# A change to a kernel

A Trainium2 kernel in raw Bass. Each change is traced through the code before it is run; then its result is given, and at the end why.

## The inputs

From the reference program:

~~~python
kernel_name = 'mk_adj_preln_d2_adj_r2_905e27'
~~~

The reference program's inputs, by name, type and shape:

~~~text
x: float32 [3327, 256]
adj: float32 [3327, 3327]
L0_gnn_W: float32 [256, 256]
L0_gnn_b: float32 [256]
L1_gnn_W1: float32 [256, 64]
L1_gnn_W2: float32 [64, 64]
L1_gnn_W3: float32 [256, 64]
L1_gnn_U1: float32 [2, 256, 256]
L1_gnn_U2: float32 [2, 256, 256]
L1_gnn_U3: float32 [2, 256, 256]
L1_gnn_gamma: float32 [256]
L1_gnn_beta: float32 [256]
~~~

## The kernel

This version passes the check below. Parts that the changes do not touch are left out, as marked.

~~~python
import concourse.bass as bass
from concourse import mybir
from contextlib import ExitStack
FP32 = mybir.dt.float32
BF16 = mybir.dt.bfloat16
FP16 = mybir.dt.float16
I32 = mybir.dt.int32
ALU = mybir.AluOpType
ACT = mybir.ActivationFunctionType
AX = mybir.AxisListType
P = 128
N = 3327
D = 256
DA = 64
DC = D // P
NT = (N + P - 1) // P
NP = NT * P
TAIL = N - (NT - 1) * P
EPS = 1e-5
NUCLEUS = 0.9
DMA = 16
BITS = float(1 << 23)
FIRST_T = (0.67657238, 1.78427799)
FIRST_MEAN = (-0.63995741, -0.94682075)
FIRST = (24.118, -122.116)
MEAN_LEAST = -30.0
UNDER_LEAST = 0x3A831000
EVALS = (2, 3)
EVALS_SCALAR = (0, 1)
LATE_AT = (2, 2)
AIM = (9.1, 7.7)
POWER = 1.62
SCALAR_POWER = 1.032
SCALAR_AIM = 0.03
SETTLED = 19.2
CEILING = 1.0001
CLIMB = (1.01, 1.02, 1.05, 1.3, 3.0)
WAYS = 10
WAY = -(-N // WAYS)
PICKS = 24
TAKE = 3.0e38
MARGIN = 10.0
TRIES = 4.0
OVER = 1.000001
HALVES = ((0, NT // 2), (NT // 2, NT))
CHUNK = 1024
LOGIT_CHUNKS = [(c, min(CHUNK, NP - c)) for c in range(0, NP, CHUNK)]
NL = len(LOGIT_CHUNKS)
LOGITS_EARLY = list(range(min(2, NL)))
LOGITS_LATE = list(range(min(2, NL), NL))
FLIP_ADJ = 8
ADJ_GROUPS = [(k, min(FLIP_ADJ, NT - k)) for k in range(0, NT, FLIP_ADJ)]
NA = len(ADJ_GROUPS)
FLIP_P = 4
P_GROUPS = [(k, min(FLIP_P, NT - k)) for k in range(0, NT, FLIP_P)]
NG = len(P_GROUPS)
def graph_layers(nc, x, adj, w0, b0, w1, w2, w3, u1, u2, u3, gamma, beta, out):
    ctx = ExitStack()
    with ctx:
        def sb(name, shape, dt=FP32):
            return ctx.enter_context(nc.sbuf_tensor(name, shape, dt))
        def sem(name):
            return ctx.enter_context(nc.semaphore(name))
        s_dram = nc.dram_tensor("s_scratch", [NT, P, NP], BF16, kind="Internal").ap()
        x1_dram = nc.dram_tensor("x1_scratch", [P, NT * D], FP32, kind="Internal").ap()
        xa_dram = nc.dram_tensor("xa_scratch", [NT, P, D], FP32, kind="Internal").ap()
        q_dram = nc.dram_tensor("q_scratch", [2, NT, DA, P], FP32, kind="Internal").ap()
        y_dram = nc.dram_tensor("y_scratch", [NT, P, D], FP32, kind="Internal").ap()
        xcur = sb("xcur", [P, NT, D])
        parts = sb("parts", [P, NT, 2, D], FP16)
        both = sb("both", [P, NT, 2, 2 * D], FP16)
        k_t = sb("k_t", [P, NP])
        y_all = parts[:, :, :, :].rearrange("p t a d -> p (t a d)").bitcast(FP32).rearrange("p (t d) -> p t d", t=NT)
        x1_all = both[:, 0:NT // 2, :, :].rearrange("p t a d -> p (t a d)").bitcast(FP32).rearrange(
            "p (t d) -> p t d", t=NT)
# ... lines 76 to 78 left out
        window = sb("window", [P, NP + 8])
# ... lines 80 to 87 left out
        q_tile = [sb(f"q_tile{b}", [P, P]) for b in range(2)]
        ht = [sb(f"ht{b}", [P, D]) for b in range(2)]
        xfb = sb("xfb", [P, 2 * D])
        turned = sb("turned", [P, (3 * DC + 1) * P])
        xfbt = turned[:, 0:2 * DC * P].rearrange("p (c i) -> p c i", c=2 * DC)
        xt = turned[:, 2 * DC * P:3 * DC * P].rearrange("p (c i) -> p c i", c=DC)
        unused = turned[:, :].bitcast(mybir.dt.uint8)[:, 0:N]
        y_tile = sb("y_tile", [P, D])
        y_in = y_tile
        qraw = sb("qraw", [DA, P])
        w0_sb = probs_t[:, 0:DC * D].rearrange("p (c n) -> p c n", c=DC)
        b0_sb = probs_t[:, DC * D:(DC + 1) * D]
        w1_sb = sb("w1_sb", [P, DC, DA])
        w3_sb = sb("w3_sb", [P, DC, 2, DA])
        w2_sb = sb("w2_sb", [DA, 2, DA])
        u_sb = sb("u_sb", [P, 3, DC, D])
        gamma_sb = u_sb[:, 0, 0, :]
        beta_sb = u_sb[:, 0, 1, :]
        ident = sb("ident", [P, P])
        ones_bf = sb("ones_bf", [P, 1], BF16)
        stats = sb("stats", [P, NT, 6])
        mean = sb("mean", [P, NT])
        var = sb("var", [P, NT])
        rstd = sb("rstd", [P, NT])
        row_n = sb("row_n", [P, NT])
        col_n = sb("col_n", [P, NT])
        deg_inv = sb("deg_inv", [P, NT])
# ... lines 115 to 131 left out
        bias = acts[:, 1:2]
# ... lines 133 to 147 left out
        which = sb("which", [P, 4], I32)
# ... lines 149 to 154 left out
        k_sum = cells[:, 1:2]
# ... lines 156 to 158 left out
        rest = sb("rest", [P, WAYS * 8])
# ... lines 160 to 187 left out
        bank = [ctx.enter_context(nc.psum_tensor(f"bank{i}", [P, 512], FP32)) for i in range(4)]
        lg = [ctx.enter_context(nc.psum_tensor(f"lg{i}", [P, CHUNK], FP32)) for i in range(2)]
        flip_ps = bank[0:2]
        pv_ps = bank[2]
        s_ps = bank[3]
# ... lines 193 to 201 left out
        x_pad = sem("x_pad")
        consts_ready = sem("consts_ready")
        var_ready = sem("var_ready")
        std_ready = sem("std_ready")
        h_ready = sem("h_ready")
        h_made = sem("h_made")
        high_made = sem("high_made")
        cols_done = sem("cols_done")
        x1_ready = sem("x1_ready")
        second_ready = sem("second_ready")
        y_norm = sem("y_norm")
        conv_done = sem("conv_done")
        conv_turned = sem("conv_turned")
        conv_turned_out = sem("conv_turned_out")
        proj_done = sem("proj_done")
        s_made = sem("s_made")
        tile_ready = sem("tile_ready")
        first_x = sem("first_x")
        first_qk_step = sem("first_qk_step")
        nat_in = [sem(f"nat_in_{n}") for n in range(2)]
        s_stored = [sem(f"s_stored_{n}") for n in range(2)]
        adj_flipped = sem("adj_flipped")
        adj_moved_v = sem("adj_moved_v")
        adj_moved_s = sem("adj_moved_s")
        conv_out = sem("conv_out")
        proj_out = sem("proj_out")
        first_turned = sem("first_turned")
        first_qk_out = sem("first_qk_out")
        logits_ready = [sem(f"logits_ready_{n}") for n in range(2)]
        logits_copied = [sem(f"logits_copied_{n}") for n in range(2)]
        expo_ready = [sem(f"expo_ready_{n}") for n in range(2)]
        probs_ready = [sem(f"probs_ready_{n}") for n in range(2)]
        p_moved = [sem(f"p_moved_{n}") for n in range(2)]
        pv_done = [sem(f"pv_done_{n}") for n in range(2)]
        x_turned = [sem(f"x_turned_{n}") for n in range(2)]
        x_t_ready = [sem(f"x_t_ready_{n}") for n in range(2)]
        qk_step = [sem(f"qk_step_{n}") for n in range(2)]
# ... lines 239 to 244 left out
        q_stored = [sem(f"q_stored_{n}") for n in range(2)]
# ... lines 246 to 253 left out
        y_done = [sem(f"y_done_{n}") for n in range(2)]
        qk_out = [sem(f"qk_out_{n}") for n in range(2)]
        free_slots = [
            *[(s_stored[n], DMA) for n in range(2)],
            (adj_flipped, 8),
            (adj_moved_v, 1),
            (adj_moved_s, 1),
            (conv_out, 1),
            (proj_out, 1),
            (first_turned, 2),
            (first_qk_out, 2),
            *[(xa_stored[n][b], DMA) for n in range(2) for b in range(2)],
            *[(y_stored[n], DMA) for n in range(2)],
            *[(q_stored[n], DMA) for n in range(2)],
            *[(s_done[n], 2) for n in range(2)],
            *[(fb_ready[n], 1) for n in range(2)],
            *[(fb_turned[n], 1) for n in range(2)],
            *[(lo_ready[n], 1) for n in range(2)],
            *[(logits_used[n], 2) for n in range(2)],
            *[(p_flipped[n], 1) for n in range(2)],
            *[(xa_ready[n], 2) for n in range(2)],
            *[(y_out[n], 1) for n in range(2)],
            *[(y_done[n], 1) for n in range(2)],
            *[(qk_out[n], 2) for n in range(2)],
        ]
        V, A, G, T = nc.vector, nc.scalar, nc.gpsimd, nc.tensor
        def tiles_loop(eng, body):
            with eng.Fori(0, NT // 2 - 1) as i:
                for b in range(2):
                    body(i * 2 + b, i, b)
            for b in range(2):
                body(NT - 2 + b, NT // 2 - 1, b)
        def is_last(t):
            return isinstance(t, int) and t == NT - 1
        def tile3(buf, t):
            return buf[:, t, :] if isinstance(t, int) else buf[:, bass.ds(t, 1), :].rearrange("p a d -> p (a d)")
        def tile4(buf, t, part):
            if isinstance(t, int):
                return buf[:, t, part, :]
            return buf[:, bass.ds(t, 1), part:part + 1, :].rearrange("p a q d -> p (a q d)")
        def dram_tile(buf, t):
            return buf[t] if isinstance(t, int) else buf[bass.ds(t, 1)].rearrange("a p n -> (a p) n")
        def flat(ap):
            return ap.rearrange("p a b -> p (a b)")
        block = ctx.enter_context(nc.Block())
        @block.sync
        def _(sp):
            def spread(v):
                return v.rearrange("(a n) -> a n", a=1).broadcast_to([P, D])
            sp.wait_ge(x_pad, 1)
            sp.dma_start(xcur[:, 0:NT - 1, :], x[0:(NT - 1) * P, :].rearrange("(t p) d -> p t d", p=P)).then_inc(x_in, DMA)
            sp.dma_start(xcur[0:TAIL, NT - 1, :], x[(NT - 1) * P:N, :]).then_inc(x_in, DMA)
            sp.dma_start(w0_sb[:, :, :], w0.rearrange("(c p) n -> p c n", p=P)).then_inc(weights_in, DMA)
            sp.dma_start(b0_sb[:, :], spread(b0)).then_inc(weights_in, DMA)
            sp.dma_start(w1_sb[:, :, :], w1.rearrange("(c p) n -> p c n", p=P)).then_inc(weights_in, DMA)
            for j in range(2):
                sp.dma_start(w3_sb[:, :, j, :], w3.rearrange("(c p) n -> p c n", p=P)).then_inc(weights_in, DMA)
                sp.dma_start(w2_sb[:, j, :], w2).then_inc(weights_in, DMA)
            def load_u(s):
                for j, u in enumerate((u1, u2, u3)):
                    sp.dma_start(u_sb[:, j, :, :], u[s].rearrange("(c p) n -> p c n", p=P)).then_inc(u_in[s], DMA)
            load_u(0)
            def store_s(t, m, b):
                sp.wait_ge(s_made, t + 1)
                sp.dma_start(dram_tile(s_dram, t), flat(s_tile[b][:, :, :])).then_inc(s_stored[b], DMA)
            tiles_loop(sp, store_s)
            sp.wait_ge(x1_ready, 1)
            sp.dma_start(x1_dram, flat(x1_all)).then_inc(x1_stored, DMA)
            for b in range(2):
                sp.wait_ge(s_stored[b], DMA * (NT // 2 + 1))
            for s in range(2):
                def load_q(t, b):
                    sp.dma_start(q_tile[b][DA * s:DA * (s + 1), :], dram_tile(q_dram[s], t)).then_inc(q_in[s][b], DMA)
                sp.wait_ge(q_stored[s], DMA * (NT + 1))
                for t in range(2):
                    load_q(t, t)
                def load_s(t, b):
                    sp.wait_ge(s_done[s], t + 1)
                    sp.dma_start(flat(s_tile[b][:, :, :]), dram_tile(s_dram, t)).then_inc(s_in[s][b], DMA)
                load_s(0, 0)
                def load(t, m, b):
                    if not (isinstance(t, int) and t >= NT - 2):
                        sp.wait_ge(logits_ready[s], (t + 1) * NL)
# ... lines 337 to 345 left out
                if s == 0:
# ... lines 347 to 349 left out
                    sp.wait_ge(y_done[0], NT + 1)
                    sp.dma_start(xcur[:, :, :], xa_dram.rearrange("t p d -> p t d")).then_inc(xa_in, DMA)
                    load_u(1)
            sp.wait_ge(y_done[1], NT + 1)
            sp.dma_start(flat(xcur[:, :, :]), x1_dram).then_inc(x1_in, DMA)
            sp.dma_start(gamma_sb, spread(gamma)).then_inc(x1_in, DMA)
            sp.dma_start(beta_sb, spread(beta)).then_inc(x1_in, DMA)
            for half, (t0, t1) in enumerate(((HALVES[0]), (HALVES[1][0], NT - 1))):
                sp.wait_ge(y_norm, half + 1)
                sp.dma_start(out[t0 * P:t1 * P, :].rearrange("(t p) d -> p t d", p=P), xcur[:, t0:t1, :]).then_inc(out_done, DMA)
            sp.dma_start(out[(NT - 1) * P:N, :], xcur[0:TAIL, NT - 1, :]).then_inc(out_done, DMA)
            sp.wait_ge(out_done, DMA * 3)
        @block.gpsimd
        def _(pool):
            for m in (ident, ident_bf):
                G.memset(m[:, :], 0.0)
            pool.drain()
            for m in (ident, ident_bf):
                G.affine_select(out=m[:, :], in_=m[:, :], compare_op=ALU.not_equal, fill=1.0, base=0,
                                pattern=[[-1, P]], channel_multiplier=1)
            G.memset(ones_bf[:, :], 1.0)
            G.memset(zeros_bf[:, :], 0.0)
            G.memset(ceiling[:, :], CEILING)
            for rank in range(8):
                G.memset(ranks[:, rank:rank + 1], float(rank))
            for slot, (of_t, of_one, way) in enumerate(((0.0, 0.0, -1.0), (0.9, 0.0, 1.0), (0.0, CEILING, 1.0), (-0.1035, 0.0, -1.0))):
                G.memset(ends_t[:, slot:slot + 1], of_t)
                G.memset(ends_c[:, slot:slot + 1], of_one)
                G.memset(sides[:, slot:slot + 1], way)
            G.memset(odd[:, :], 0.0)
            for b in range(2):
                G.memset(natural[b][:, N:NP], 0.0)
            G.memset(window[:, N:NP], 0.0)
            G.memset(window[:, NP:NP + 8], -1.0)
            pool.drain()
            pool.nop().then_inc(consts_ready, 1)
            def load_adj(t, m, b):
                pool.wait_ge(adj_flipped, (t - 1) * NA + 8)
                pool.wait_ge(x_in, DMA * 2)
                if is_last(t):
                    G.memset(natural[b][:, :], 0.0)
                    pool.drain()
                    pool.dma_start(natural[b][0:TAIL, 0:N], adj[(NT - 1) * P:N, :]).then_inc(nat_in[b], DMA)
                else:
                    pool.dma_start(natural[b][:, 0:N], adj[bass.ds(t * P, P), :]).then_inc(nat_in[b], DMA)
            tiles_loop(pool, load_adj)
            pool.wait_ge(x1_stored, DMA)
            def low_parts(t, m, b):
                pool.wait_ge(fb_ready[0], t + 2)
                G.tensor_tensor(tile4(both, t, 1), xfb[:, :], tile4(both, t, 0), ALU.subtract).then_inc(lo_ready[0], 1)
            tiles_loop(pool, low_parts)
        @block.scalar
        def _(act):
            act.wait_ge(var_ready, 1)
            A.activation(rstd[:, :], var[:, :], ACT.Sqrt).then_inc(std_ready, 1)
            for half, (t0, t1) in enumerate(HALVES):
                act.wait_ge(h_made, half + 1)
                A.activation(parts[:, t0:t1, 0, :], x1_all[:, t0:t1, :], ACT.Copy).then_inc(high_made, 1)
            def convolve(t, m, b):
                act.wait_ge(s_stored[b], DMA * (m + 1))
                for g, (k0, n) in enumerate(ADJ_GROUPS):
                    if g % 2:
                        act.wait_ge(adj_flipped, t * NA + g + 9)
                        A.activation(flat(s_tile[b][:, k0:k0 + n, :]), flip_ps[1][:, :].bitcast(BF16)[:, 0:n * P],
                                          ACT.Copy).then_inc(adj_moved_s, 1)
                act.wait_ge(conv_done, t + 1)
                A.activation(y_tile[:, :], s_ps[:, 0:D], ACT.Copy)
                A.activation(row_n[:, bass.ds(t, 1)], s_ps[:, D:D + 1], ACT.Copy).then_inc(conv_out, 1)
                act.wait_ge(conv_turned, t + 1)
                A.activation(flat(xt[:, :, :]), pv_ps[:, 0:D], ACT.Copy).then_inc(conv_turned_out, 1)
            tiles_loop(act, convolve)
            act.wait_ge(var_ready, 2)
            A.activation(rstd[:, :], var[:, :], ACT.Sqrt).then_inc(std_ready, 1)
            def query_key(t, half, steps, outs):
                raw_query_key(t, half, steps, outs)
                second_query(t, half, steps, outs)
            def raw_query_key(t, half, steps, outs):
                r0, r1 = DA * half, DA * (half + 1)
                act.wait_ge(steps, t * 2 + 1)
                A.activation(qraw[:, :], flip_ps[0][0:DA, 0:P], ACT.Copy)
                A.activation(k_t[r0:r1, bass.ds(t * P, P)], flip_ps[0][r0:r1, P:2 * P], ACT.Copy).then_inc(outs, 1)
            def second_query(t, half, steps, outs):
                r0, r1 = DA * half, DA * (half + 1)
                act.wait_ge(steps, t * 2 + 2)
                act.wait_ge(q_stored[half], DMA * (t + 1))
                A.activation(q_stage[r0:r1, :], flip_ps[0][r0:r1, 2 * P:3 * P], ACT.Copy).then_inc(outs, 1)
                act.wait_ge(outs, t * 2 + 4)
                act.dma_start(dram_tile(q_dram[half], t), q_stage[r0:r1, :]).then_inc(q_stored[half], DMA)
            def first_query_key(t, m, b):
                act.wait_ge(first_turned, t + 3)
                A.activation(flat(xt[:, :, :]), pv_ps[:, D:2 * D], ACT.Copy).then_inc(first_x, 1)
                query_key(t, 0, first_qk_step, first_qk_out)
            tiles_loop(act, first_query_key)
            act.wait_ge(second_ready, 1)
            act.wait_ge(x1_stored, DMA)
            for s in range(2):
                act.drain()
                r0, r1 = DA * s, DA * (s + 1)
                def exponentials(t, b):
                    act.wait_ge(logits_copied[s], t + 1)
                    A.activation(expo[b][:, 0:N], expo[b][:, 0:N], ACT.Exp, bias=neg_max[b],
                                 accum_out=total[b])
                    act.drain()
                    A.activation(first[:, :], total[b].bitcast(I32), ACT.Copy, scale=FIRST_T[s], bias=FIRST[s] * BITS)
                    A.activation(slack[b], total[b], ACT.Copy, scale=1.0 - NUCLEUS)
                    A.activation(target[b], total[b], ACT.Copy, scale=NUCLEUS)
# ... lines 456 to 464 left out
                def refine(b, r):
                    if r >= EVALS_SCALAR[s]:
                        return
                    A.activation(unused, expo[b][:, 0:N], ACT.Sign, scale=-1.0, bias=first_cut[b], accum_out=signs[:, :])
                    act.drain()
                    A.activation(unused, expo[b][:, 0:N], ACT.Relu, scale=-1.0, bias=first_cut[b], accum_out=lack[:, :])
                    A.activation(neg_count[:, :], signs[:, :], ACT.Copy, scale=-0.5, bias=-N / 2.0 - 0.25)
                    act.drain()
                    A.activation(side[:, :], neg_count[:, :], ACT.Identity, scale=first_cut[b], bias=lack[:, :])
                    act.drain()
                    A.activation(step_by[:, :], side[:, :].bitcast(I32), ACT.Identity, scale=-SCALAR_POWER, bias=bias[:, :])
                    act.drain()
                    last = A.activation(first_cut[b].bitcast(I32), first_cut[b].bitcast(I32), ACT.Identity, bias=step_by[:, :])
                    if r == EVALS_SCALAR[s] - 1:
                        last.then_inc(expo_ready[s], 1)
                    else:
                        act.drain()
                def diffused(t):
                    act.wait_ge(s_done[s], t + 3)
                    act.wait_ge(fb_turned[s], t + 1)
                    if s == 0:
                        act.wait_ge(lo_ready[0], t + 1)
                    A.activation(xfb[:, 0:D], s_ps[:, 0:D], ACT.Copy, scale=row_inv[:, bass.ds(t, 1)])
                    last = A.activation(xfb[:, D:2 * D], s_ps[:, 0:D] if s == 0 else s_ps[:, D:2 * D], ACT.Copy,
                                        scale=col_inv[:, bass.ds(t, 1)])
                    if s == 0:
                        act.drain()
                        last = A.activation(tile4(both, t, 0), xfb[:, :], ACT.Copy)
                    last.then_inc(fb_ready[s], 1)
                def step(t, m, b):
                    more = not (isinstance(t, int) and t >= NT - 2)
                    for g, (k0, n) in enumerate(P_GROUPS):
                        act.wait_ge(p_flipped[s], t * NG + g + 2)
                        A.activation(probs_t[:, k0 * P:(k0 + n) * P], flip_ps[g % 2][:, 0:n * P], ACT.Copy).then_inc(p_moved[s], 1)
                    if more:
                        exponentials(t + 2, b)
                        refine(b, 0)
                    act.wait_ge(pv_done[s], t + 1)
                    if s == 0:
                        act.wait_ge(xa_stored[0][b], DMA * (m + 1))
                    A.activation(ht[b][:, :], pv_ps[:, 0:D], ACT.Copy, scale=kept_inv[b]).then_inc(xa_ready[s], 1)
                    if more:
                        refine(b, 1)
                    act.drain()
                    act.wait_ge(fb_turned[s], t + 2)
                    if s == 0:
                        act.wait_ge(xa_ready[0], t + 3)
                        act.dma_start(dram_tile(xa_dram, t), ht[b][:, :]).then_inc(xa_stored[0][b], DMA)
                    act.wait_ge(x_turned[s], t + 1)
                    A.activation(flat(xfbt[:, :, :]), flip_ps[1][:, :], ACT.Copy)
                    A.activation(flat(xt[:, :, :]), pv_ps[:, D:2 * D], ACT.Copy).then_inc(x_t_ready[s], 1)
                    if s == 0:
                        query_key(t, 1, qk_step[0], qk_out[0])
                    if not is_last(t):
                        diffused(t + 1)
                    act.wait_ge(y_done[s], t + 2)
                    if s == 0:
                        act.wait_ge(y_stored[0], DMA * (t + 1))
                        A.activation(y_tile[:, :], pv_ps[:, 0:D], ACT.Copy).then_inc(y_out[0], 1)
                        act.wait_ge(y_out[0], t + 2)
                        act.dma_start(dram_tile(y_dram, t), y_tile[:, :]).then_inc(y_stored[0], DMA)
                    else:
                        A.activation(tile3(y_all, t), pv_ps[:, 0:D], ACT.Copy).then_inc(y_out[1], 1)
                for t in range(2):
                    exponentials(t, t)
                    for r in range(EVALS_SCALAR[s]):
                        refine(t, r)
                diffused(0)
                tiles_loop(act, step)
            act.wait_ge(var_ready, 3)
            A.activation(rstd[:, :], var[:, :], ACT.Sqrt).then_inc(std_ready, 1)
        @block.tensor
        def _(pe):
            pe.wait_ge(consts_ready, 1)
            pe.wait_ge(h_ready, 1)
            pe.wait_ge(weights_in, DMA * 7)
            T.matmul(lg[0][:, 0:NT], zeros_bf[:, :], zeros_bf[:, 0:NT], start=True, stop=True)
            def turn_convolved(t):
                pe.wait_ge(conv_out, t + 2)
# ... lines 544 to 547 left out
            def project(t):
                pe.wait_ge(conv_turned_out, t + 1)
                for c in range(DC):
                    last = T.matmul(pv_ps[:, D:2 * D], xt[:, c, :], w0_sb[:, c, :], start=(c == 0), stop=(c == DC - 1))
                last.then_inc(proj_done, 1)
            def convolve(t, m, b, first=False):
# ... lines 554 to 559 left out
                for g, (k0, n) in enumerate(ADJ_GROUPS):
                    pe.wait_ge(adj_moved_s if g % 2 else adj_moved_v, t * (NA // 2) + g // 2 + 1)
                    view = flip_ps[g % 2][:, :].bitcast(BF16)
                    for k in range(n):
# ... lines 564 to 584 left out
            project(NT - 1)
            T.matmul(lg[0][:, 0:NT], zeros_bf[:, :], zeros_bf[:, 0:NT], start=False, stop=True, skip_group_check=True).then_inc(cols_done, 1)
            def query_key(t, half, steps, outs):
                for c in range(DC):
                    T.matmul(flip_ps[0][0:DA, 0:P], w1_sb[:, c, :], xt[:, c, :], start=(c == 0), stop=(c == DC - 1))
                for c in range(DC):
                    last = T.matmul(flip_ps[0][:, P:2 * P], flat(w3_sb[:, c, :, :]), xt[:, c, :], start=(c == 0),
                                    stop=(c == DC - 1))
                last.then_inc(steps, 1)
                pe.wait_ge(outs, t * 2 + 3)
                T.matmul(flip_ps[0][:, 2 * P:3 * P], flat(w2_sb[:, :, :]), qraw[:, :], start=True, stop=True).then_inc(steps, 1)
            def first_query_key(t, m, b):
                pe.wait_ge(tile_ready, t + 1)
                pe.wait_ge(first_qk_out, t * 2 + 2)
                for c in range(DC):
                    last = T.transpose(pv_ps[:, D + c * P:D + (c + 1) * P], ht[b][:, c * P:(c + 1) * P], ident[:, :])
                last.then_inc(first_turned, 1)
                pe.wait_ge(first_x, t + 1)
                query_key(t, 0, first_qk_step, first_qk_out)
            tiles_loop(pe, first_query_key)
            pe.wait_ge(first_qk_out, 2 * NT + 2)
            pe.wait_ge(second_ready, 1)
            for s in range(2):
                r0, r1 = DA * s, DA * (s + 1)
                def logits(t, b, uses, chunks):
                    pe.wait_ge(q_in[s][b], DMA * uses)
                    for c in chunks:
                        c0, w = LOGIT_CHUNKS[c]
                        pe.wait_ge(logits_used[s], t * NL + c + 1)
                        for c1 in range(0, w, 512):
                            n = min(512, w - c1)
                            last = T.matmul(lg[c % 2][:, c1:c1 + n], q_tile[b][r0:r1, :], k_t[r0:r1, c0 + c1:c0 + c1 + n],
                                            start=True, stop=True)
                        last.then_inc(logits_ready[s], 1)
# ... lines 619 to 627 left out
                def step(t, m, b):
                    more = not (isinstance(t, int) and t >= NT - 2)
                    if more:
                        logits(t + 2, b, m + 2, LOGITS_EARLY)
                    pe.wait_ge(probs_ready[s], t + 1)
                    for g, (k0, n) in enumerate(P_GROUPS):
                        if g >= 2:
                            pe.wait_ge(p_moved[s], t * NG + g - 1)
                        for k in range(n):
                            last = T.transpose(flip_ps[g % 2][:, k * P:(k + 1) * P],
                                               window[:, (k0 + k) * P:(k0 + k + 1) * P], ident[:, :])
                        last.then_inc(p_flipped[s], 1)
                    if more:
                        logits(t + 2, b, m + 2, LOGITS_LATE)
                    pe.wait_ge(y_out[s], t + 1)
                    pe.wait_ge(p_moved[s], (t + 1) * NG)
                    for k in range(NT):
                        last = T.matmul(pv_ps[:, 0:D], probs_t[:, k * P:(k + 1) * P], xcur[:, k, :], start=(k == 0),
                                        stop=(k == NT - 1))
                    last.then_inc(pv_done[s], 1)
                    pe.wait_ge(fb_ready[s], t + 2)
                    for c in range(2 * DC):
                        last = T.transpose(flip_ps[1][:, c * P:(c + 1) * P], xfb[:, c * P:(c + 1) * P], ident[:, :])
                    last.then_inc(fb_turned[s], 1)
                    if not is_last(t):
                        diffuse(t + 1, 1 - b, m + 1 + b)
                    pe.wait_ge(xa_ready[s], t + 3)
                    for c in range(DC):
                        last = T.transpose(pv_ps[:, D + c * P:D + (c + 1) * P], ht[b][:, c * P:(c + 1) * P], ident[:, :])
                    last.then_inc(x_turned[s], 1)
                    pe.wait_ge(x_t_ready[s], t + 1)
                    if s == 0:
                        query_key(t, 1, qk_step[0], qk_out[0])
                    if s == 0:
                        T.matmul(pv_ps[:, 0:D], ident[:, :], tile3(xcur, t), start=True, stop=False)
                    else:
                        pe.wait_ge(y_loaded[1], DMA * (t + 1))
                        T.matmul(pv_ps[:, 0:D], ident[:, :], y_in[:, :], start=True, stop=False)
                    for j, turned_part in enumerate((xfbt[:, 0:DC, :], xfbt[:, DC:2 * DC, :], xt[:, :, :])):
                        for c in range(DC):
                            last = T.matmul(pv_ps[:, 0:D], turned_part[:, c, :], u_sb[:, j, c, :], start=False,
                                            stop=(j == 2 and c == DC - 1))
                    last.then_inc(y_done[s], 1)
                    if s == 0:
                        pe.wait_ge(qk_out[0], (t + 1) * 2 + 2)
# ... lines 673 to 682 left out
        def _(dve):
            for slots, count in free_slots:
                dve.sem_inc(slots, count)
            V.memset(xcur[:, NT - 1, :], 0.0).then_inc(x_pad, 1)
            dve.wait_ge(x_in, DMA * 2)
            def norm_stats(src):
                dve.drain()
                tiles_loop(dve, lambda t, m, b: V.bn_stats(tile3(stats, t), tile3(src, t)))
                dve.drain()
                V.tensor_tensor(mean[:, :], stats[:, :, 1], stats[:, :, 4], ALU.add)
                V.tensor_tensor(rstd[:, :], stats[:, :, 1], stats[:, :, 4], ALU.subtract)
                V.tensor_tensor(var[:, :], stats[:, :, 2], stats[:, :, 5], ALU.add)
                dve.drain()
                V.tensor_scalar(mean[:, :], mean[:, :], 0.5, None, ALU.mult)
                V.tensor_tensor(rstd[:, :], rstd[:, :], rstd[:, :], ALU.mult)
                V.tensor_scalar(var[:, :], var[:, :], 1.0 / D, EPS, ALU.mult, ALU.add)
                dve.drain()
                V.scalar_tensor_tensor(out=var[:, :], in0=rstd[:, :], scalar=0.25, in1=var[:, :], op0=ALU.mult,
                                       op1=ALU.add)
                dve.drain()
            def over_features(numbers, t0, t1):
                return numbers[:, t0:t1].rearrange("p (t a) -> p t a", a=1).broadcast_to([P, t1 - t0, D])
            def over_tiles(row, n):
                return row.rearrange("p (a d) -> p a d", a=1).broadcast_to([P, n, D])
            def stds(n):
                dve.nop().then_inc(var_ready, 1)
                dve.wait_ge(std_ready, n)
                V.reciprocal(rstd[:, :], rstd[:, :])
                dve.drain()
            def normalised(dst, src, t):
                V.tensor_scalar(dst, src, mean[:, bass.ds(t, 1)], rstd[:, bass.ds(t, 1)], ALU.subtract, ALU.mult)
                dve.drain()
            def rectified_parts(t, h):
                V.tensor_scalar(h, h, 0.0, None, ALU.max)
                dve.drain()
                V.tensor_copy(tile4(parts, t, 0), h)
                dve.drain()
                V.tensor_tensor(tile4(parts, t, 1), h, tile4(parts, t, 0), ALU.subtract)
                dve.drain()
# ... lines 722 to 733 left out
            dve.drain()
            dve.nop().then_inc(h_ready, 1)
            dve.wait_ge(consts_ready, 1)
            dve.wait_ge(weights_in, DMA * 7)
            def convolve(t, m, b):
                dve.wait_ge(s_stored[b], DMA * (m + 1))
                for g, (k0, n) in enumerate(ADJ_GROUPS):
                    if g % 2 == 0:
                        dve.wait_ge(adj_flipped, t * NA + g + 9)
                        V.tensor_copy(flat(s_tile[b][:, k0:k0 + n, :]), flip_ps[0][:, :].bitcast(BF16)[:, 0:n * P]).then_inc(adj_moved_v, 1)
                dve.wait_ge(conv_done, t + 1)
                V.tensor_tensor(tile3(s_tile[b], t), tile3(s_tile[b], t), ident_bf[:, :], ALU.add).then_inc(s_made, 1)
                dve.wait_ge(proj_done, t + 1)
                V.scalar_tensor_tensor(out=tile3(x1_all, t), in0=b0_sb[:, :], scalar=row_n[:, bass.ds(t, 1)],
                                            in1=pv_ps[:, D:2 * D], op0=ALU.mult, op1=ALU.add).then_inc(proj_out, 1)
            tiles_loop(dve, convolve)
            dve.wait_ge(cols_done, 1)
# ... lines 751 to 755 left out
            dve.drain()
            V.reciprocal(deg_inv[:, :], deg_inv[:, :])
            for sums, inverse in ((row_n, row_inv), (col_n, col_inv)):
                V.tensor_scalar(inverse[:, :], sums[:, :], 1.0, 1e-12, ALU.add, ALU.max)
                dve.drain()
                V.reciprocal(inverse[:, :], inverse[:, :])
            dve.drain()
            V.tensor_scalar(real_row[:, :], ident[:, P - 1:P], -1.0, 1.0, ALU.mult, ALU.add)
            dve.drain()
            def first_result(t, m, b):
                V.scalar_tensor_tensor(out=tile3(x1_all, t), in0=tile3(x1_all, t), scalar=deg_inv[:, bass.ds(t, 1)],
                                       in1=tile3(xcur, t), op0=ALU.mult, op1=ALU.add)
            tiles_loop(dve, first_result)
            dve.drain()
            dve.nop().then_inc(x1_ready, 1)
            norm_stats(x1_all)
            stds(2)
            def second_norm(t, m, b):
                dve.wait_ge(first_turned, t + 1)
                normalised(ht[b][:, :], tile3(x1_all, t), t)
                rectified_parts(t, ht[b][:, :])
                V.tensor_copy(tile3(xcur, t), ht[b][:, :]).then_inc(tile_ready, 1)
            tiles_loop(dve, second_norm)
            dve.drain()
            dve.nop().then_inc(second_ready, 1)
            def exps(b, c0, c1):
                if isinstance(b, int):
                    return expo_all[:, b, c0:c1]
                return expo_all[:, bass.ds(b, 1), c0:c1].rearrange("p a n -> p (a n)")
            def of_two(buf, b):
                return buf[:, b:b + 1] if isinstance(b, int) else buf[:, bass.ds(b, 1)]
            def found_of(b, c0, c1):
                if isinstance(b, int):
                    return found[:, b, c0:c1]
                return found[:, bass.ds(b, 1), c0:c1].rearrange("p a n -> p (a n)")
            for s in range(2):
                def copy_logits(t, b, chunks):
                    for c in chunks:
                        c0, w = LOGIT_CHUNKS[c]
                        dve.wait_ge(logits_ready[s], t * NL + c + 1)
                        V.tensor_scalar(exps(b, c0, c0 + w), lg[c % 2][:, 0:w], 1.0, None, ALU.mult, ALU.max,
                                             accum_out=maxes[:, c:c + 1]).then_inc(logits_used[s], 1)
                    if NL - 1 not in chunks:
                        return
# ... lines 800 to 802 left out
                    V.tensor_scalar(of_two(centre_all, b), exps(b, N, N + 1), top[:, :], MEAN_LEAST, ALU.subtract, ALU.max)
                    V.tensor_scalar(of_two(neg_max_all, b), top[:, :], -1.0, None, ALU.mult).then_inc(logits_copied[s], 1)
                def mass_under(b, out):
                    V.scalar_tensor_tensor(out=out, in0=exps(b, 0, N), scalar=cut, in1=exps(b, 0, N),
                                           op0=ALU.is_lt, op1=ALU.mult, accum_out=under[:, :])
# ... lines 808 to 971 left out
                def step(t, m, b):
# ... lines 973 to 1000 left out
                    with dve.Else():
# ... lines 1002 to 1015 left out
                        with dve.While(left):
# ... lines 1017 to 1026 left out
                            with dve.While(left):
# ... lines 1028 to 1031 left out
                                dve.reg_load(left, odd_n[0:1, 0:1])
                            V.scalar_tensor_tensor(out=window[:, 0:N], in0=window[:, 0:N], scalar=0.0, in1=exps(b, 0, N),
                                                   op0=ALU.max, op1=ALU.subtract, accum_out=kept[:, :])
                            dve.drain()
                    dve.end_ifs()
                    dve.wait_ge(xa_ready[s], t + 1)
                    V.reciprocal(of_two(kept_inv_all, b), kept[:, :]).then_inc(probs_ready[s], 1)
                    dve.drain()
                r0, r1 = DA * s, DA * (s + 1)
                if s == 0:
                    dve.wait_ge(first_qk_out, 2 * NT + 2)
                else:
                    dve.wait_ge(qk_out[0], 2 * NT + 2)
                V.tensor_reduce(out=k_sum[r0:r1], in_=k_t[r0:r1, 0:N], axis=AX.X, op=ALU.add)
                dve.drain()
                V.tensor_scalar(k_t[r0:r1, N:N + 1], k_sum[r0:r1], 1.0 / N, None, ALU.mult).then_inc(k_mean, 1)
                if s == 1:
                    dve.wait_ge(p_flipped[0], NT * NG + 1)
                copy_logits(0, 0, LOGITS_EARLY + LOGITS_LATE)
                with dve.Fori(0, NT // 2 - 1) as i:
                    with dve.Fori(0, 2) as b:
                        step(i * 2 + b, i, b)
                for b in range(2):
                    step(NT - 2 + b, NT // 2 - 1, b)
            dve.wait_ge(y_out[1], NT + 1)
            norm_stats(y_all)
            stds(3)
            tiles_loop(dve, lambda t, m, b: V.tensor_scalar(tile3(y_all, t), tile3(y_all, t), mean[:, bass.ds(t, 1)],
                                                            rstd[:, bass.ds(t, 1)], ALU.subtract, ALU.mult))
            dve.drain()
            dve.wait_ge(x1_in, DMA * 3)
            for t0, t1 in HALVES:
                y = y_all[:, t0:t1, :]
                V.tensor_tensor(y, y, over_tiles(gamma_sb, t1 - t0), ALU.mult)
                dve.drain()
                V.tensor_tensor(y, y, over_tiles(beta_sb, t1 - t0), ALU.add)
                dve.drain()
                V.tensor_tensor(xcur[:, t0:t1, :], xcur[:, t0:t1, :], y, ALU.add).then_inc(y_norm, 1)
_INS = ["x", "adj", "L0_gnn_W", "L0_gnn_b", "L1_gnn_W1", "L1_gnn_W2", "L1_gnn_W3", "L1_gnn_U1", "L1_gnn_U2",
        "L1_gnn_U3", "L1_gnn_gamma", "L1_gnn_beta"]
def kernel(**inputs):
# ... lines 1073 to 1077 left out
    for name in _INS:
        a = np.ascontiguousarray(inputs[name])
        arrays[f"in_{name}"] = a
        args.append(nc.dram_tensor(f"in_{name}", a.shape, mybir.dt.from_np(a.dtype), kind="ExternalInput").ap())
    args.append(nc.dram_tensor("result", (N, D), FP32, kind="ExternalOutput").ap())
# ... lines 1083 to 1086 left out
~~~

## The check

Each version is built for the chip and then run in the instruction-level simulator with its race detector on. The run must end, and the outputs must be finite and agree with the reference within bounds. A version can fail by a data race, a semaphore race, a deadlock, NaN or inf, wrong values, a read of memory that it has not written, or a refusal by the build. The simulator fills memory that was never written with NaN and refuses most reads of bytes that still belong to an earlier tile.

## Change 1, to the kernel above

~~~diff
--- before.py
+++ after.py
@@ -51,6 +51,9 @@
 FLIP_ADJ = 8
 ADJ_GROUPS = [(k, min(FLIP_ADJ, NT - k)) for k in range(0, NT, FLIP_ADJ)]
 NA = len(ADJ_GROUPS)
+TEAM = 4
+TEAMS = [(k, min(TEAM, NT - k)) for k in range(0, NT, TEAM)]
+NTEAM = len(TEAMS)
 FLIP_P = 4
 P_GROUPS = [(k, min(FLIP_P, NT - k)) for k in range(0, NT, FLIP_P)]
 NG = len(P_GROUPS)
@@ -95,6 +98,9 @@
         y_tile = sb("y_tile", [P, D])
         y_in = y_tile
         qraw = sb("qraw", [DA, P])
+        turned_team = [window[:, b * TEAM * D:(b + 1) * TEAM * D] for b in range(2)]
+        qraw_team = [window[0:DA, (2 * D + b * P) * TEAM:(2 * D + (b + 1) * P) * TEAM] for b in range(2)]
+        q_team = [window[DA:2 * DA, (2 * D + b * P) * TEAM:(2 * D + (b + 1) * P) * TEAM] for b in range(2)]
         w0_sb = probs_t[:, 0:DC * D].rearrange("p (c n) -> p c n", c=DC)
         b0_sb = probs_t[:, DC * D:(DC + 1) * D]
         w1_sb = sb("w1_sb", [P, DC, DA])
@@ -208,7 +214,11 @@
         high_made = sem("high_made")
         cols_done = sem("cols_done")
         x1_ready = sem("x1_ready")
-        second_ready = sem("second_ready")
+        moments = sem("moments")
+        deviations = sem("deviations")
+        norm_ready = sem("norm_ready")
+        high_second = sem("high_second")
+        low_second = sem("low_second")
         y_norm = sem("y_norm")
         conv_done = sem("conv_done")
         conv_turned = sem("conv_turned")
@@ -217,7 +227,13 @@
         s_made = sem("s_made")
         tile_ready = sem("tile_ready")
         first_x = sem("first_x")
-        first_qk_step = sem("first_qk_step")
+        keys_done = sem("keys_done")
+        raw_done = sem("raw_done")
+        queries_done = sem("queries_done")
+        keys_out = sem("keys_out")
+        team_stored = [sem(f"team_stored_{b}") for b in range(2)]
+        raw_out = sem("raw_out")
+        queries_out = sem("queries_out")
         nat_in = [sem(f"nat_in_{n}") for n in range(2)]
         s_stored = [sem(f"s_stored_{n}") for n in range(2)]
         adj_flipped = sem("adj_flipped")
@@ -226,7 +242,6 @@
         conv_out = sem("conv_out")
         proj_out = sem("proj_out")
         first_turned = sem("first_turned")
-        first_qk_out = sem("first_qk_out")
         logits_ready = [sem(f"logits_ready_{n}") for n in range(2)]
         logits_copied = [sem(f"logits_copied_{n}") for n in range(2)]
         expo_ready = [sem(f"expo_ready_{n}") for n in range(2)]
@@ -260,11 +275,9 @@
             (adj_moved_s, 1),
             (conv_out, 1),
             (proj_out, 1),
-            (first_turned, 2),
-            (first_qk_out, 2),
             *[(xa_stored[n][b], DMA) for n in range(2) for b in range(2)],
             *[(y_stored[n], DMA) for n in range(2)],
-            *[(q_stored[n], DMA) for n in range(2)],
+            (q_stored[1], DMA),
             *[(s_done[n], 2) for n in range(2)],
             *[(fb_ready[n], 1) for n in range(2)],
             *[(fb_turned[n], 1) for n in range(2)],
@@ -319,12 +332,20 @@
             tiles_loop(sp, store_s)
             sp.wait_ge(x1_ready, 1)
             sp.dma_start(x1_dram, flat(x1_all)).then_inc(x1_stored, DMA)
+            for g, (t0, n) in enumerate(TEAMS):
+                sp.wait_ge(queries_out, g + 1)
+                sp.dma_start(q_dram[0, t0:t0 + n].rearrange("t d p -> d t p"),
+                             q_team[g % 2][:, 0:n * P].rearrange("d (t p) -> d t p", p=P)).then_inc(team_stored[g % 2], DMA)
             for b in range(2):
                 sp.wait_ge(s_stored[b], DMA * (NT // 2 + 1))
             for s in range(2):
                 def load_q(t, b):
                     sp.dma_start(q_tile[b][DA * s:DA * (s + 1), :], dram_tile(q_dram[s], t)).then_inc(q_in[s][b], DMA)
-                sp.wait_ge(q_stored[s], DMA * (NT + 1))
+                if s == 0:
+                    for b in range(2):
+                        sp.wait_ge(team_stored[b], DMA * ((NTEAM + 1 - b) // 2))
+                else:
+                    sp.wait_ge(q_stored[1], DMA * (NT + 1))
                 for t in range(2):
                     load_q(t, t)
                 def load_s(t, b):
@@ -393,6 +414,11 @@
                 else:
                     pool.dma_start(natural[b][:, 0:N], adj[bass.ds(t * P, P), :]).then_inc(nat_in[b], DMA)
             tiles_loop(pool, load_adj)
+            for g, (t0, n) in enumerate(TEAMS):
+                pool.wait_ge(high_second, g + 1)
+                for t in range(t0, t0 + n):
+                    last = G.tensor_tensor(parts[:, t, 1, :], xcur[:, t, :], parts[:, t, 0, :], ALU.subtract)
+                last.then_inc(low_second, 1)
             pool.wait_ge(x1_stored, DMA)
             def low_parts(t, m, b):
                 pool.wait_ge(fb_ready[0], t + 2)
@@ -418,8 +444,6 @@
                 act.wait_ge(conv_turned, t + 1)
                 A.activation(flat(xt[:, :, :]), pv_ps[:, 0:D], ACT.Copy).then_inc(conv_turned_out, 1)
             tiles_loop(act, convolve)
-            act.wait_ge(var_ready, 2)
-            A.activation(rstd[:, :], var[:, :], ACT.Sqrt).then_inc(std_ready, 1)
             def query_key(t, half, steps, outs):
                 raw_query_key(t, half, steps, outs)
                 second_query(t, half, steps, outs)
@@ -435,12 +459,38 @@
                 A.activation(q_stage[r0:r1, :], flip_ps[0][r0:r1, 2 * P:3 * P], ACT.Copy).then_inc(outs, 1)
                 act.wait_ge(outs, t * 2 + 4)
                 act.dma_start(dram_tile(q_dram[half], t), q_stage[r0:r1, :]).then_inc(q_stored[half], DMA)
-            def first_query_key(t, m, b):
-                act.wait_ge(first_turned, t + 3)
-                A.activation(flat(xt[:, :, :]), pv_ps[:, D:2 * D], ACT.Copy).then_inc(first_x, 1)
-                query_key(t, 0, first_qk_step, first_qk_out)
-            tiles_loop(act, first_query_key)
-            act.wait_ge(second_ready, 1)
+            def deviation(g):
+                t0, n = TEAMS[g]
+                act.wait_ge(moments, g + 1)
+                A.activation(rstd[:, t0:t0 + n], var[:, t0:t0 + n], ACT.Sqrt).then_inc(deviations, 1)
+            def raw_queries(g):
+                n = TEAMS[g][1]
+                act.wait_ge(raw_done, g + 1)
+                A.activation(qraw_team[g % 2][:, 0:n * P], pv_ps[0:DA, 0:n * P], ACT.Copy).then_inc(raw_out, 1)
+            def queries(g):
+                n = TEAMS[g][1]
+                act.wait_ge(queries_done, g + 1)
+                if g >= 2:
+                    act.wait_ge(team_stored[g % 2], DMA * (g // 2))
+                A.activation(q_team[g % 2][:, 0:n * P], s_ps[DA:2 * DA, 0:n * P], ACT.Copy).then_inc(queries_out, 1)
+            deviation(0)
+            for g, (t0, n) in enumerate(TEAMS):
+                if g + 1 < NTEAM:
+                    deviation(g + 1)
+                act.wait_ge(norm_ready, g + 1)
+                for t in range(t0, t0 + n):
+                    A.activation(xcur[:, t, :], x1_all[:, t, :], ACT.Relu, scale=rstd[:, t:t + 1], bias=mean[:, t:t + 1]).then_inc(
+                        tile_ready, 1)
+                if g > 0:
+                    raw_queries(g - 1)
+                act.drain()
+                A.activation(parts[:, t0:t0 + n, 0, :], xcur[:, t0:t0 + n, :], ACT.Copy).then_inc(high_second, 1)
+                act.wait_ge(first_turned, g + 1)
+                A.activation(turned_team[g % 2][:, 0:n * D], lg[g % 2][:, 0:n * D], ACT.Copy).then_inc(first_x, 1)
+                if g > 0:
+                    queries(g - 1)
+            raw_queries(NTEAM - 1)
+            queries(NTEAM - 1)
             act.wait_ge(x1_stored, DMA)
             for s in range(2):
                 act.drain()
@@ -531,7 +581,7 @@
                         refine(t, r)
                 diffused(0)
                 tiles_loop(act, step)
-            act.wait_ge(var_ready, 3)
+            act.wait_ge(var_ready, 2)
             A.activation(rstd[:, :], var[:, :], ACT.Sqrt).then_inc(std_ready, 1)
         @block.tensor
         def _(pe):
@@ -593,17 +643,38 @@
                 last.then_inc(steps, 1)
                 pe.wait_ge(outs, t * 2 + 3)
                 T.matmul(flip_ps[0][:, 2 * P:3 * P], flat(w2_sb[:, :, :]), qraw[:, :], start=True, stop=True).then_inc(steps, 1)
-            def first_query_key(t, m, b):
-                pe.wait_ge(tile_ready, t + 1)
-                pe.wait_ge(first_qk_out, t * 2 + 2)
+            def second_queries(g):
+                n = TEAMS[g][1]
+                pe.wait_ge(raw_out, g + 1)
+                if g > 0:
+                    pe.wait_ge(queries_out, g)
+                T.matmul(s_ps[:, 0:n * P], flat(w2_sb[:, :, :]), qraw_team[g % 2][:, 0:n * P], start=True,
+                         stop=True).then_inc(queries_done, 1)
+            for g, (t0, n) in enumerate(TEAMS):
+                pe.wait_ge(tile_ready, t0 + n)
+                if g >= 2:
+                    pe.wait_ge(first_x, g - 1)
+                for j in range(n):
+                    for c in range(DC):
+                        last = T.transpose(lg[g % 2][:, (c * n + j) * P:(c * n + j + 1) * P], xcur[:, t0 + j, c * P:(c + 1) * P],
+                                           ident[:, :])
+                last.then_inc(first_turned, 1)
+                if g > 0:
+                    second_queries(g - 1)
+                pe.wait_ge(first_x, g + 1)
+                if g >= 2:
+                    pe.wait_ge(keys_out, g - 1)
                 for c in range(DC):
-                    last = T.transpose(pv_ps[:, D + c * P:D + (c + 1) * P], ht[b][:, c * P:(c + 1) * P], ident[:, :])
-                last.then_inc(first_turned, 1)
-                pe.wait_ge(first_x, t + 1)
-                query_key(t, 0, first_qk_step, first_qk_out)
-            tiles_loop(pe, first_query_key)
-            pe.wait_ge(first_qk_out, 2 * NT + 2)
-            pe.wait_ge(second_ready, 1)
+                    last = T.matmul(flip_ps[g % 2][:, 0:n * P], flat(w3_sb[:, c, :, :]), turned_team[g % 2][:, c * n * P:(c + 1) * n * P],
+                                    start=(c == 0), stop=(c == DC - 1))
+                last.then_inc(keys_done, 1)
+                for c in range(DC):
+                    last = T.matmul(pv_ps[0:DA, 0:n * P], w1_sb[:, c, :], turned_team[g % 2][:, c * n * P:(c + 1) * n * P],
+                                    start=(c == 0), stop=(c == DC - 1))
+                last.then_inc(raw_done, 1)
+            second_queries(NTEAM - 1)
+            pe.wait_ge(queries_out, NTEAM)
+            pe.wait_ge(low_second, NTEAM)
             for s in range(2):
                 r0, r1 = DA * s, DA * (s + 1)
                 def logits(t, b, uses, chunks):
@@ -762,22 +833,51 @@
             dve.drain()
             V.tensor_scalar(real_row[:, :], ident[:, P - 1:P], -1.0, 1.0, ALU.mult, ALU.add)
             dve.drain()
-            def first_result(t, m, b):
-                V.scalar_tensor_tensor(out=tile3(x1_all, t), in0=tile3(x1_all, t), scalar=deg_inv[:, bass.ds(t, 1)],
-                                       in1=tile3(xcur, t), op0=ALU.mult, op1=ALU.add)
-            tiles_loop(dve, first_result)
+            def result_moments(g):
+                t0, n = TEAMS[g]
+                cols = slice(t0, t0 + n)
+                for t in range(t0, t0 + n):
+                    V.scalar_tensor_tensor(out=x1_all[:, t, :], in0=x1_all[:, t, :], scalar=deg_inv[:, t:t + 1], in1=xcur[:, t, :],
+                                           op0=ALU.mult, op1=ALU.add)
+                dve.drain()
+                for t in range(t0, t0 + n):
+                    V.bn_stats(stats[:, t, :], x1_all[:, t, :])
+                dve.drain()
+                V.tensor_tensor(mean[:, cols], stats[:, cols, 1], stats[:, cols, 4], ALU.add)
+                V.tensor_tensor(rstd[:, cols], stats[:, cols, 1], stats[:, cols, 4], ALU.subtract)
+                V.tensor_tensor(var[:, cols], stats[:, cols, 2], stats[:, cols, 5], ALU.add)
+                dve.drain()
+                V.tensor_scalar(mean[:, cols], mean[:, cols], -0.5, None, ALU.mult)
+                V.tensor_tensor(rstd[:, cols], rstd[:, cols], rstd[:, cols], ALU.mult)
+                V.tensor_scalar(var[:, cols], var[:, cols], 1.0 / D, EPS, ALU.mult, ALU.add)
+                dve.drain()
+                last = V.scalar_tensor_tensor(out=var[:, cols], in0=rstd[:, cols], scalar=0.25, in1=var[:, cols], op0=ALU.mult,
+                                              op1=ALU.add)
+                last.then_inc(moments, 1)
+            def normaliser(g):
+                t0, n = TEAMS[g]
+                cols = slice(t0, t0 + n)
+                dve.wait_ge(deviations, g + 1)
+                V.reciprocal(rstd[:, cols], rstd[:, cols])
+                dve.drain()
+                V.tensor_tensor(mean[:, cols], mean[:, cols], rstd[:, cols], ALU.mult).then_inc(norm_ready, 1)
+            def keys(g):
+                t0, n = TEAMS[g]
+                dve.wait_ge(keys_done, g + 1)
+                V.tensor_scalar(k_t[0:DA, t0 * P:(t0 + n) * P], flip_ps[g % 2][0:DA, 0:n * P], 1.0, None, ALU.mult, ALU.add,
+                                accum_out=rest[0:DA, g:g + 1]).then_inc(keys_out, 1)
+            result_moments(0)
+            for g in range(NTEAM):
+                if g + 1 < NTEAM:
+                    result_moments(g + 1)
+                    if g + 2 == NTEAM:
+                        dve.drain()
+                        dve.nop().then_inc(x1_ready, 1)
+                normaliser(g)
+                if g > 0:
+                    keys(g - 1)
+            keys(NTEAM - 1)
             dve.drain()
-            dve.nop().then_inc(x1_ready, 1)
-            norm_stats(x1_all)
-            stds(2)
-            def second_norm(t, m, b):
-                dve.wait_ge(first_turned, t + 1)
-                normalised(ht[b][:, :], tile3(x1_all, t), t)
-                rectified_parts(t, ht[b][:, :])
-                V.tensor_copy(tile3(xcur, t), ht[b][:, :]).then_inc(tile_ready, 1)
-            tiles_loop(dve, second_norm)
-            dve.drain()
-            dve.nop().then_inc(second_ready, 1)
             def exps(b, c0, c1):
                 if isinstance(b, int):
                     return expo_all[:, b, c0:c1]
@@ -1039,10 +1139,10 @@
                     dve.drain()
                 r0, r1 = DA * s, DA * (s + 1)
                 if s == 0:
-                    dve.wait_ge(first_qk_out, 2 * NT + 2)
+                    V.tensor_reduce(out=k_sum[r0:r1], in_=rest[0:DA, 0:NTEAM], axis=AX.X, op=ALU.add)
                 else:
                     dve.wait_ge(qk_out[0], 2 * NT + 2)
-                V.tensor_reduce(out=k_sum[r0:r1], in_=k_t[r0:r1, 0:N], axis=AX.X, op=ALU.add)
+                    V.tensor_reduce(out=k_sum[r0:r1], in_=k_t[r0:r1, 0:N], axis=AX.X, op=ALU.add)
                 dve.drain()
                 V.tensor_scalar(k_t[r0:r1, N:N + 1], k_sum[r0:r1], 1.0 / N, None, ALU.mult).then_inc(k_mean, 1)
                 if s == 1:
@@ -1055,7 +1155,7 @@
                     step(NT - 2 + b, NT // 2 - 1, b)
             dve.wait_ge(y_out[1], NT + 1)
             norm_stats(y_all)
-            stds(3)
+            stds(2)
             tiles_loop(dve, lambda t, m, b: V.tensor_scalar(tile3(y_all, t), tile3(y_all, t), mean[:, bass.ds(t, 1)],
                                                             rstd[:, bass.ds(t, 1)], ALU.subtract, ALU.mult))
             dve.drain()
~~~

### Trace

1. Hunks in order.
 - TEAM=4 gives TEAMS starts 0,4,…,24, with NTEAM=7 and last n=2.
 - New window views: turned_team at columns 0–1023 and 1024–2047; qraw_team (partitions 0–63) and q_team (64–127) at 2048–2559 and 2560–3071.
 - Semaphores: second_ready, first_qk_step and first_qk_out go; moments, deviations, norm_ready, high_second, low_second, keys_*, raw_*, queries_* and team_stored arrive. Presets of first_turned and q_stored[0] go.
 - SP stores q by team. Pool makes the low halves of parts. ACT does square roots, Relu, copies and query moves. PE transposes into lg, then keys into flip_ps, raw queries into pv_ps, second queries into s_ps. DVE does per-team moments, reciprocals and key moves with sums in rest. s=0 k_sum reads rest. The last norm uses count 2.

2. Views. The window has 3336 columns; the views end at 3072, so the Pool's zeros and -1 at 3327 and above survive. No SBUF is added. Team layout is (c*n+j)*P: n=4 fills 1024 columns of lg, n=2 fills 512, and no 128-column piece straddles a bank. The matmul slice c*n*P:(c+1)*n*P matches. Each output is at most 512 fp32, one bank, as the Trainium skill requires on its PSUM page.

3. Does the first use of lg[0] collide with the column sums? PE waits `tile_ready` 4; ACT raises it after norm_ready, DVE after `cols_done` and its later reads. This also orders the convolution's final reads of flip_ps, s_ps and pv_ps. Closed.

4. Reuse of lg and turned_team. Team 2 waits `first_x` 1, the copy of team 0. At team 6 it waits 5, the copy of team 4. ACT rewrites turned_team[g%2] after `raw_queries(g-1)`, which waited raw_done g, so all matmuls through g-1 are finished. The two buffers never overlap a reader.

5. flip_ps: team g≥2 waits keys_out g-1, which is keys(g-2) moved. pv_ps: before team g's raw matmul, PE passed `second_queries(g-1)` with raw_out g, so ACT has read g-1. s_ps: second_queries(g) waits queries_out g, which is g-1 read. None of these banks sees PE and a reader together. The partitions agree too: flat w3 and w2 duplicate columns, so keys are taken from 0:64 and queries from 64:128.

6. qraw_team[g%2] is rewritten in ACT trip g+1; queries(g-2) was in trip g-1 and waited queries_done g-1. q_team: g=2 waits team_stored[0] 16, g=3 team_stored[1] 16, g=6 team_stored[0] 48. Can a later DMA on the same semaphore fill that wait? The next one on that semaphore needs queries_out from the copy behind the wait, so no. SP's final waits are 64 (teams 0,2,4,6) and 48 (1,3,5), with all stores complete.

7. Is there a cycle through x1_ready? SP performs team stores only after x1_ready. ACT stops at the end of trip 3, in queries(2), until team_stored[0] is 16. DVE must reach trip 5's `result_moments(6)`. Trip 4 needs deviations 5, raised by deviation(4) at the start of ACT trip 3. keys(3) needs keys_done 4; PE trip 3 needs raw_out 3 (ACT trip 3), queries_out 2 (ACT trip 2), first_x 4 (ACT trip 3, before queries(2)) and keys_out 2 (DVE trip 2). All are available. DVE then raises x1_ready before normaliser(5), which would need the blocked ACT. The cycle is open by exactly that placement.

8. Other waits, trip 0: ACT deviation(1) needs moments 2, given by DVE's result_moments(1) before normaliser(0). Middle trip g: PE raises first_turned before second_queries(g-1), and ACT's raw_queries(g-1) comes before its first_turned wait. Last: raw_queries(6) takes raw_done 7, PE second_queries(6) takes raw_out 7 and queries_out 6, queries(6) takes queries_done 7 and team_stored[0] 48. The chain terminates.

9. Moments. DVE drains between x1_all, bn_stats, combinations and the final var write; `moments` sits on that write. ACT's square root writes only its team's columns of rstd; the next DVE moments touch another team. mean becomes -(mean)·rstd after a drain, and Relu(x*rstd + that) equals the old rectified normalisation apart from rounding. ACT writes xcur of g only after DVE read it in result_moments(g).

10. parts: ACT drains before copying xcur to the high part, then high_second; Pool subtracts and raises low_second on the last instruction. Each Q7 core takes its shares in order, and completion joins all eight, so 7 covers all earlier ones. Pool reads and writes only SBUF, and its operands were written by ACT, not another Q7 core. PE waits low_second 7 before s=0.

11. x1_all aliases both. Pool's low_parts and ACT's diffused writes come after x1_stored; ACT's Relu reads precede its own writes, with `act.drain()` between them, and Pool follows fb_ready.

12. Keys. tensor_scalar with op1 add and accum_out follows the form of copy_logits with max. Seven sums land in rest[0:64,0:7], drained before tensor_reduce. The last sum includes padding column 3327, whereas the old one stopped at N. Is it zero? x padding is zeroed, the last natural tile is zeroed, so y and row_n there are 0 and x1 is 0; the negated mean times rstd is ±0, Relu gives 0, the key is 0. An infinite deg_inv would have put NaN into x1_all before this change also. The sum agrees.

13. Removed waits. PE no longer waits for ACT's key moves; DVE makes them now and writes k_mean after. The PE wait on k_mean falls in left-out lines; the column N write there was already DVE's and needed ordering in the old code. First-step window writes by DVE follow logits_ready, which follows q_in, SP's team_stored waits and queries_out 7. PE's lg reuse follows first_x 7.

14. var_ready now reaches 2 in total and both `stds(2)` and ACT's wait say 2. q_stored[1] keeps its preset; q_stored[0] has no remaining printed user. The DMA's SBUF side keeps partitions in dim 0 (64,n,128), with the DRAM side permuted to the same shape.

15. Forecast: no fault follows from the printed lines. The riskiest access is the q_team overwrite at team 2, tied to SP behind x1_ready; the increment placed at `g + 2 == NTEAM` before normaliser closes it. Remaining uncertainty lies in left-out waits and builder checks.

Verdict before the run: it passes the check (chance of passing: 85 in 100).

### Result

The version passed the check. It also gave the right result on a Trainium2 chip.

## Why change 1 passed

A near version failed with a semaphore race:

~~~text
SemaphoreRace: Activation (I-574) waits for semaphore $185 q_stored_0 >= 32, which can be met by SP (I-97) (incremented it to 32) and also by SP (I-99) (incremented it to 48): on hardware the wait may pass after either.
~~~

From that version to this one:

~~~diff
--- before.py
+++ after.py
@@ -232,4 +232,5 @@
         queries_done = sem("queries_done")
         keys_out = sem("keys_out")
+        team_stored = [sem(f"team_stored_{b}") for b in range(2)]
         raw_out = sem("raw_out")
         queries_out = sem("queries_out")
@@ -277,5 +278,5 @@
             *[(xa_stored[n][b], DMA) for n in range(2) for b in range(2)],
             *[(y_stored[n], DMA) for n in range(2)],
-            *[(q_stored[n], DMA) for n in range(2)],
+            (q_stored[1], DMA),
             *[(s_done[n], 2) for n in range(2)],
             *[(fb_ready[n], 1) for n in range(2)],
@@ -335,5 +336,5 @@
                 sp.wait_ge(queries_out, g + 1)
                 sp.dma_start(q_dram[0, t0:t0 + n].rearrange("t d p -> d t p"),
-                             q_team[g % 2][:, 0:n * P].rearrange("d (t p) -> d t p", p=P)).then_inc(q_stored[0], DMA)
+                             q_team[g % 2][:, 0:n * P].rearrange("d (t p) -> d t p", p=P)).then_inc(team_stored[g % 2], DMA)
             for b in range(2):
                 sp.wait_ge(s_stored[b], DMA * (NT // 2 + 1))
@@ -341,5 +342,9 @@
                 def load_q(t, b):
                     sp.dma_start(q_tile[b][DA * s:DA * (s + 1), :], dram_tile(q_dram[s], t)).then_inc(q_in[s][b], DMA)
-                sp.wait_ge(q_stored[s], DMA * ((NTEAM if s == 0 else NT) + 1))
+                if s == 0:
+                    for b in range(2):
+                        sp.wait_ge(team_stored[b], DMA * ((NTEAM + 1 - b) // 2))
+                else:
+                    sp.wait_ge(q_stored[1], DMA * (NT + 1))
                 for t in range(2):
                     load_q(t, t)
@@ -467,5 +472,5 @@
                 act.wait_ge(queries_done, g + 1)
                 if g >= 2:
-                    act.wait_ge(q_stored[0], DMA * g)
+                    act.wait_ge(team_stored[g % 2], DMA * (g // 2))
                 A.activation(q_team[g % 2][:, 0:n * P], s_ps[DA:2 * DA, 0:n * P], ACT.Copy).then_inc(queries_out, 1)
             deviation(0)
~~~

The likeliest break is the reuse of `q_team[g % 2]`: ACT must wait for team 0's store before it overwrites buffer 0 for team 2, and SP's stores of teams 0 and 1 may both be in flight at that wait.

In the near version both stores raised `q_stored[0]`, preset to 16, and ACT waited for `DMA * g` = 32. The message says the wait >= 32 can be met by SP (I-97), reaching 32, and by SP (I-99), reaching 48; from the preset of 16, those are the stores of teams 0 and 1. The Trainium skill's DMA page gives the physical rule: engines finish independently, so a later DMA's early increments can fill an earlier DMA's count on a shared semaphore.

Here `.then_inc(team_stored[g % 2], DMA)` and `act.wait_ge(team_stored[g % 2], DMA * (g // 2))` split the counts by buffer. Team 2 waits for 16 on `team_stored[0]`. The next increment there is team 2's own store, which needs `queries_out` 3, raised by the copy behind the wait. Teams 3 and 6 wait for 16 and 48 in the same way. SP's closing waits are 64 and 48, for four and three stores.

No deadlock follows from stores queued behind `x1_ready`: it rises at g = 5, before `normaliser(5)`, which needs `deviation(5)` from ACT's trip 4.

The trace in hindsight. Step 6 decided it: it asked whether "a later DMA on the same semaphore" could fill the wait and closed it with the gate on `queries_out`. Its 16, 16, 48 and SP's 64 and 48 recount correctly.

Step 15 is false where it says of the q_team overwrite that the increment at `g + 2 == NTEAM` "closes it". The placement of that increment avoids the cycle of step 7; `act.wait_ge(team_stored[g % 2], DMA * (g // 2))` protects the overwrite.

Steps 3, 12 and 13 rest partly on left-out lines: the reads after `cols_done`, the source of `deg_inv`, and PE's wait on `k_mean`. The pass settles those doubts for the inputs run, the chip run included.

To carry over. When per-tile DMA stores become double-buffered stores with two in flight and a wait is to cover only one of them, check that each buffer has its own completion semaphore and that its next increment is ordered after the wait on the current count, or after the increments which that wait counts.
